# A change to a kernel

A Trainium2 kernel in raw Bass for eight cores. Each change is traced through the code before it is run; then its result is given, and at the end why.

## The inputs

From the reference program:

~~~python
kernel_name = 'mk_seq_postln_d1_jaxref_2048_4ccf0b'
~~~

The reference program's inputs, by name, type and shape, before any split over the cores:

~~~text
L0_attn_hidden_states: float32 [1, 8192, 2048]
L0_attn_wq: float32 [2048, 2048]
L0_attn_bq: float32 [2048]
L0_attn_wk: float32 [2048, 2048]
L0_attn_bk: float32 [2048]
L0_attn_wv: float32 [2048, 2048]
L0_attn_bv: float32 [2048]
L0_attn_wo: float32 [2048, 2048]
L0_attn_bo: float32 [2048]
L0_ffn_w_up: float32 [4096, 2048]
L0_ffn_w_down: float32 [2048, 4096]
~~~

## The kernel

This version passes the check below. Parts that the changes do not touch are left out, as marked.

~~~python
import math
import contextlib
import numpy as np
import concourse.bass as bass
import concourse.mybir as mybir
from concourse.ap import AP
from concourse.bass_utils import run_bass_kernel_spmd
F32 = mybir.dt.float32
BF16 = mybir.dt.bfloat16
F16 = mybir.dt.float16
F8 = mybir.dt.float8e4
AX = mybir.AluOpType
ACT = mybir.ActivationFunctionType
AXL = mybir.AxisListType
S, D, DF = 8192, 2048, 4096
NH, NCORES = 16, 8
T, NT = 1024, 8
NQ = 104
NWIN, QW, KW = 13, 8, 80
GW = NWIN * 128
NCH, NFCH = 16, 32
# ... lines 22 to 26 left out
RND = 12582912.0
RND16 = 1536.0
SBATCH = [(0, 4), (4, 4), (8, 5)]
NXR = 64
XRW = 1792
NREST = 4 * XRW
OWN0 = 7 * 128
NPAIR = 64
class Sig:
    def __init__(self, sem, name, marks):
        self.sem, self.name, self.n = sem, name, 0
        self.marks, self.seen = marks, {}
    def up(self, inst, key=None, by=1):
        inst.then_inc(self.sem, by)
        self.n += by
        if key is not None:
            self.seen[key] = self.n
        return inst
    def dma(self, inst, key=None):
        return self.up(inst, key, 16)
    def __getitem__(self, key):
        return self.marks[self.name, key] if self.marks else 1
def _hadamard(n):
    h = np.array([[1.0]], dtype=np.float32)
    while h.shape[0] < n:
        h = np.block([[h, h], [h, -h]])
# ... lines 53 to 63 left out
def _stage(inputs):
# ... lines 65 to 93 left out
    for c in range(NCORES):
# ... lines 95 to 104 left out
        for h in range(NH):
            for i in range(QW):
                for j in range(10 * i, 10 * i + 10):
                    mask[h * QW + i, 0, j] = ISQD
                    slot = (NWIN - 1) * QW + i
                    if slot < nq and q0 + (NWIN - 1) * KW + j < S:
# ... lines 111 to 114 left out
        m["xt_own"] = np.ascontiguousarray(
            own.reshape(NT, 128, NCH, 128).transpose(0, 3, 2, 1)
            .reshape(NT, 128, D))
        m["xr"] = np.ascontiguousarray(
            xr.reshape(4, XRW, NCH, 128).transpose(2, 0, 3, 1)
            .reshape(NXR, 128, XRW))
# ... lines 121 to 136 left out
def build_program(marks):
# ... lines 138 to 143 left out
    xto_d = din("xt_own", [NT, 128, D])
    xr_d = din("xr", [NXR, 128, XRW])
# ... lines 146 to 152 left out
    wup_d = din("wup", [NFCH, 128, D])
    wdn_d = din("wdn", [NFCH, 128, D])
# ... lines 155 to 165 left out
    with contextlib.ExitStack() as stk:
        ent = stk.enter_context
        def sig(name):
            s = Sig(ent(nc.semaphore(name)), name, marks)
            sigs.append(s)
            return s
        mem = ent(nc.sbuf_tensor("mem", [128, 53184], F32))
        pb = [ent(nc.psum_tensor(f"pb{i}", [128, 512], F32)) for i in range(8)]
        def at(off, cols, dt=F32):
            n = cols * {F32: 4, BF16: 2, F16: 2, F8: 1}[dt] // 4
            v = mem.ap()[:, off // 4: off // 4 + n]
            return v if dt == F32 else v.bitcast(dt)
# ... lines 178 to 181 left out
        raw = [at(R2 + 8192 * i, D) for i in range(3)]
        xpart = at(155648, NXR)
# ... lines 184 to 210 left out
            st_n[0] += n
            return v
        wabs = stat(64)
        smax, ssum, sem_, sdinv, sa = (stat(NWIN) for _ in range(5))
        csv = stat(NH)
        xs1, xs2 = stat(NH), stat(NH)
        wtot, wscale, winv, wtmp = (stat(2) for _ in range(4))
        zsq, zvar, zsd, zr, zu, zmx, hk = (stat(NT) for _ in range(7))
        tmp = stat(16)
        ytmp = stat(16)
# ... lines 221 to 241 stand in the diff
        upr = [at(155648 + 4096 * i, 2 * D, F8) for i in range(3)]
        uprb = [at(155648 + 4096 * i, D, BF16) for i in range(3)]
        hq16 = at(167936, DF, F16)
        TT = at(176128, D)
        rp = [at(184320 + 2048 * i, 512) for i in range(2)]
        HL = 5
        hh = [at(188416 + 2048 * i, 512, BF16) for i in range(HL)]
        hl = [at(188416 + 2048 * i + 1024, 512, BF16) for i in range(HL)]
        dn = [at(65536 + 16384 * i, 8 * D, F8) for i in range(2)]
        yo = [184320, 192512, 155648, 98304, 106496, 114688, 122880, 163840]
        y = [at(o, D) for o in yo]
        mb = at(172032, D)
        ydump = at(180224, D, BF16)
        d_c, d_q, d_bo, d_hh = sig("d_c"), sig("d_q"), sig("d_bo"), sig("d_hh")
# ... lines 256 to 262 stand in the diff
        d_yi = [sig(f"d_yi{i}") for i in range(NT)]
        d_m, d_m7, d_yo = sig("d_m"), sig("d_m7"), sig("d_yo")
        v_x, v_at, a_at, p_at = sig("v_x"), sig("v_at"), sig("a_at"), sig("p_at")
        v_w, a_w, p_w = sig("v_w"), sig("a_w"), sig("p_w")
        v_z, a_z, p_z = sig("v_z"), sig("a_z"), sig("p_z")
        v_f, a_f, p_f = sig("v_f"), sig("a_f"), sig("p_f")
        v_y, a_y, p_y = sig("v_y"), sig("a_y"), sig("p_y")
        def bcast_rows(src, n):
            return AP(src.tensor, src.offset, [[0, n], [1, D]])
        uses = []
        def ring(kind, t, n):
            uses.extend((kind, t, k) for k in range(n))
        ring("b", 0, 4)
# ... lines 276 to 293 stand in the diff
                return 2 * (i // 8), i % 8
            if m >= 4 and m % 2 == 0 and (m - 4) // 2 < 32:
                i = (m - 4) // 2
                return 2 * (i // 8) + 1, i % 8
            return None
        NSTEP = NPAIR + 3
        hb = {}
        for m in range(NSTEP):
            if blocks_at(m):
                hb[blocks_at(m)] = 3 + len(hb) % 3
# ... lines 304 to 307 left out
            a, b = 2 * (q - 1), 2 * (q - 1) + 1
            out = [(a, k) for k in range(9) if k // 2 == s - 2]
            out += [(b, k) for k in range(9) if k == s - 6]
            return out
        def flips_at(m):
            q, s = m // 16, m % 16
            if 1 <= q <= 3 and s in (7, 8):
                return [(2 * (q - 1), 2 * (s - 7) + k) for k in range(2)]
            if 1 <= q <= 3 and s == 15:
                return [(2 * (q - 1) + 1, k) for k in range(2)]
# ... lines 318 to 323 stand in the diff
            if s < 72:
# ... lines 325 to 343 stand in the diff
            [(2, t) for t in range(8)] + [(3, t) for t in range(8)]
        def sync_prog(sp):
            d_q.dma(sp.dma_start(out=xqt[:, :], in_=xq_d))
            d_q.dma(sp.dma_start(out=bqb[0:NQ, :], in_=bcast_rows(bq_d, NQ)),
                    "all")
            d_c.dma(sp.dma_start(out=ident[:, :], in_=ident_d), "id")
            d_c.dma(sp.dma_start(out=bkt[:, :], in_=bk_d))
            d_c.dma(sp.dma_start(out=bvt[:, :], in_=bv_d))
            d_c.dma(sp.dma_start(out=mask[:, :], in_=mask_d), "all")
            for i in range(32):
                if i >= 3:
                    sp.wait_ge(p_at.sem, p_at["w", i - 3])
                src = (wq_d if i < 16 else wk_d)[i % 16 * 128:
                                                 i % 16 * 128 + 128, :]
                d_w[i % 3].dma(sp.dma_start(out=wsl[i % 3][:, :], in_=src), i)
            def keys(w):
# ... lines 360 to 365 left out
                d_xt[w % 2].dma(sp.dma_start(out=xwt[w % 2][:, :],
                                             in_=xwt_d[w]), w)
            def vals(w):
                if w >= 2:
                    sp.wait_ge(p_at.sem, p_at["g", w - 2, 3])
                d_xw[w % 2].dma(sp.dma_start(
# ... lines 372 to 381 left out
            for i in range(32, 35):
                sp.wait_ge(p_at.sem, p_at["w", i - 3])
                d_w[i % 3].dma(sp.dma_start(
# ... lines 385 to 387 left out
            d_bo.dma(sp.dma_start(out=bob[0:NQ, :], in_=bcast_rows(bo_d, NQ)),
                     "all")
            for i in range(35, 64):
                sp.wait_ge(p_at.sem, p_at["w", i - 3])
                src = (wv_d if i < 48 else wo_d)[i % 16 * 128:
                                                 i % 16 * 128 + 128, :]
                d_w[i % 3].dma(sp.dma_start(out=wsl[i % 3][:, :], in_=src), i)
            sp.wait_ge(v_at.sem, v_at["band"])
            d_bp.dma(sp.dma_start(out=band_park, in_=band[0:NQ, :]), "all")
            for m in range(16):
                sp.wait_ge(a_w.sem, a_w["sgn", 0, 2 * m + 1])
                d_pk[m % 3].dma(sp.dma_start(out=wup_park[m],
                                             in_=uprb[m % 3][:, :]), m)
            for m in range(16, NPAIR):
                sp.wait_ge(p_f.sem, p_f["up", m - 3])
# ... lines 403 to 405 left out
                d_up[m % 3].dma(sp.dma_start(out=uprb[m % 3][:, :],
                                             in_=wup_park[m % 16]), m)
            def own(t):
                d_yi[t].dma(sp.dma_start(
                    out=y[t][:, :], in_=x_own[t * 128:(t + 1) * 128, :]), t)
            sp.wait_ge(p_f.sem, p_f["up", NPAIR - 1])
# ... lines 412 to 424 left out
            d_m.dma(sp.dma_start(out=mb[:, :],
                                 in_=bcast_rows(band_park[NQ - 1:NQ, :], 128)),
                    "all")
            sp.wait_ge(v_y.sem, v_y["m", 6])
            d_m7.dma(sp.dma_start(out=mb[0:NQ, :], in_=band_park))
            d_m7.dma(sp.dma_start(
                out=mb[NQ:128, :],
                in_=bcast_rows(band_park[NQ - 1:NQ, :], 128 - NQ)), "all")
            for t in range(NT):
                sp.wait_ge(v_y.sem, v_y["y", t])
                d_yo.dma(sp.dma_start(out=y_out[t * 128:(t + 1) * 128, :],
                                      in_=y[t][:, :]), t)
# ... lines 437 to 464 stand in the diff
            def claim(b):
                if b in seen_by:
                    s, key = seen_by[b]
                    te.wait_ge(s.sem, s[key])
            te.wait_ge(d_q.sem, d_q["all"])
            for cc in range(NCH):
                te.wait_ge(d_w[cc % 3].sem, d_w[cc % 3][cc])
                for ns in range(4):
                    mm = te.matmul(
                        pb[ns][0:NQ, :], xqt[:, cc * NQ:(cc + 1) * NQ],
# ... lines 475 to 610 left out
            p = p_z
            def bank(*use):
                claim(zb[use])
                return zb[use]
# ... lines 615 to 626 left out
            def meanrow():
# ... lines 628 to 630 left out
                for g in range(4):
                    b = bank("m", 0, g)
                    for j in range(4):
                        for ts in range(2):
                            c0 = (4 * g + j) * 128 + NQ
                            mm = te.matmul(
                                pb[b][0:128 - NQ, :],
                                (bh if ts == 0 else bl)[:, c0:c0 + 128 - NQ],
# ... lines 639 to 642 left out
            def had(t, g):
                b = bank("f", t, g)
                if g == 0:
                    te.wait_ge(v_z.sem, v_z["xl", t])
                for j in range(4):
                    c0 = (4 * g + j) * 128
                    for src in (xh[t], xl[t]) + ((bh, bl) if t == 7 else ()):
                        mm = te.matmul(
                            pb[b][:, :], src[:, c0:c0 + 128],
                            hh4[:, j * 512:(j + 1) * 512],
                            start=(j == 0 and src is xh[t]),
                            stop=(t == 7 and j == 3 and src is bl))
                if t < 7:
                    te.wait_ge(v_z.sem, v_z["ml", g])
                    for row in (fmh, fml):
                        mm = te.matmul(
                            pb[b][:, :], onesb[0:1, :],
                            row[0:1, g * 512:(g + 1) * 512],
                            start=False, stop=(row is fml))
                p.up(mm, ("f", t, g))
                seen_by[b] = ((a_z, ("f", t, g)) if g % 2 == 0
                              else (v_z, ("bf", t, g)))
            def flipq(t):
                te.wait_ge(v_z.sem, v_z["q", t])
                for k in range(2):
                    b = bank("q", t, k)
                    out = pb[b].ap().bitcast(F16)
                    for j in range(8):
                        cc = 8 * k + j
                        mm = te.transpose(
                            out[:, j * 128:(j + 1) * 128],
                            q16[:, cc * 128:(cc + 1) * 128],
                            ident16[:, :])
                    p.up(mm, ("xq", t, k))
                    seen_by[b] = (a_z, ("xq", t, k))
            def wsum(m, b):
                claim(b)
                te.wait_ge(v_w.sem, v_w["sum", m])
                p_w.up(te.matmul(pb[b][:, 0:1], ones[:, :], wtot[:, m:m + 1],
                                 start=True, stop=True), m)
# ... lines 683 to 695 stand in the diff
                claim(b)
                if m % 16 == 0:
                    te.wait_ge(a_z.sem, a_z["xq", 2 * q + 1, 1])
                if m < 16:
                    te.wait_ge(a_w.sem, a_w["sgn", 0, 2 * m + 1])
                else:
                    te.wait_ge(d_up[m % 3].sem, d_up[m % 3][m])
                for c in range(2):
                    for cc in range(NCH):
                        c0 = c * D + cc * 128
                        mm = te.matmul(
                            pb[b][:, c * 256:(c + 1) * 256],
                            upr[m % 3][:, c0:c0 + 128],
# ... lines 709 to 712 left out
            def had2(t, g):
# ... lines 714 to 717 left out
                for j in range(4):
                    n, c0 = n0 + j // 2, j % 2 * 256 + t % 2 * 128
                    for ts in range(2):
                        src = (hh if ts == 0 else hl)[n % HL]
                        mm = te.matmul(
                            pb[b][:, :], src[:, c0:c0 + 128],
# ... lines 724 to 730 left out
                te.wait_ge(v_f.sem, v_f["q", t])
                out = pb[b].ap().bitcast(F16)
                for j in range(8):
                    fc = 8 * k + j
                    mm = te.transpose(out[:, j * 128:(j + 1) * 128],
                                      hq16[:, fc * 128:(fc + 1) * 128],
                                      ident16[:, :])
                p_f.up(mm, ("t", t, k))
                seen_by[b] = (a_f, ("hqk", t, k))
# ... lines 740 to 752 stand in the diff
                    flip2(t, k, 6 + k % 2)
                if m == 50:
                    wsum(1, 7)
            for n, (q, t) in enumerate(downs):
                if n == 6:
                    for k in range(4):
                        flip2(6, k, 4 + k)
                if n == 10:
                    for k in range(4):
# ... lines 762 to 766 left out
                for fc in range(NFCH):
                    if fc % 4 == 0 and t == 0:
                        i = 8 * q + fc // 4
                        te.wait_ge(a_w.sem, a_w["sgn", 1, i])
                    c0 = fc * 512
                    mm = te.matmul(
                        pb[b][:, :], hq[t][:, fc * 128:(fc + 1) * 128],
                        dn[q % 2][:, c0:c0 + 512],
                        start=(fc == 0), stop=(fc == NFCH - 1))
                p_y.up(mm, ("dn", q, t))
                seen_by[b] = (v_y, ("e", q, t))
        def vector_prog(ve):
            v_at.up(ve.memset(ones[:, :], 1.0))
            v_at.up(ve.memset(sm[:, :], 0.0))
# ... lines 781 to 789 stand in the diff
                v_x.up(ve.tensor_reduce(
                    wpart[:, w * NCH:(w + 1) * NCH],
                    apx(xwt[w % 2], 0, [[KW, NCH], [1, KW]]), AXL.X,
                    AX.add), ("wr", w))
            add_tiles(0, 8)
            v = v_at
            ve.wait_ge(p_at.sem, p_at["w", 15])
            ve.wait_ge(d_q.sem, d_q["all"])
            for ns in range(4):
                c = slice(ns * 512, (ns + 1) * 512)
# ... lines 800 to 814 left out
            def softmax(bi):
# ... lines 816 to 835 left out
                v.up(ve.tensor_reduce(cut[0], full, AXL.X, AX.max))
# ... lines 837 to 841 left out
                v.up(ve.tensor_reduce(cut[1], full, AXL.X, AX.add))
# ... lines 843 to 872 left out
            v.up(ve.tensor_reduce(
                xs1[:, :], apx(xpart, 0, [[4, NCH], [1, 4]]), AXL.X, AX.add))
            v.up(ve.tensor_reduce(
                xs2[:, :], apx(wpart, 0, [[1, NCH], [NCH, NWIN]]), AXL.X,
# ... lines 877 to 898 left out
            for b in range(4):
                v.up(ve.tensor_copy(csv[:, 4 * b:4 * b + 4],
                                    apx(pb[b].ap(), NQ - 1, [[NQ, 4]])))
            ve.wait_ge(v.sem, v.n)
            for h in range(NH):
                v.up(ve.scalar_tensor_tensor(
                    apx(ctxt, h * NQ, [[QW, NWIN], [1, QW]]),
                    apx(abc, h * QW, [[128, NWIN], [1, QW]]),
                    csv[:, h:h + 1],
# ... lines 908 to 917 stand in the diff
            for ns in range(4):
                c = slice(ns * 512, (ns + 1) * 512)
                v.up(ve.tensor_tensor(band[0:NQ, c], pb[4 + ns][0:NQ, :],
                                      bob[0:NQ, c], AX.add), "band")
            def recip(v, dst, src, scr):
                ve.wait_ge(v.sem, v.n)
                v.up(ve.reciprocal(dst, src))
                ve.wait_ge(v.sem, v.n)
                v.up(ve.tensor_tensor(scr, src, dst, AX.mult))
# ... lines 927 to 929 left out
                v.up(ve.tensor_tensor(dst, dst, scr, AX.mult))
                ve.wait_ge(v.sem, v.n)
            def wsum(m):
                ve.wait_ge(a_w.sem, a_w["abs", m, 31])
                v_w.up(ve.tensor_reduce(wtot[:, m:m + 1],
                                        wabs[:, 32 * m:32 * m + 32],
                                        AXL.X, AX.add), ("sum", m))
            def wscl(m, b):
                c = slice(m, m + 1)
                ve.wait_ge(p_w.sem, p_w[m])
                v_w.up(ve.tensor_scalar(wscale[:, c], pb[b][:, 0:1], WMEAN,
                                        EPS, AX.mult, AX.max), ("tot", m))
# ... lines 942 to 950 stand in the diff
                c0 = 4 * k * 128
                ve.wait_ge(a_z.sem, a_z["bh", k])
                v.up(ve.scalar_tensor_tensor(
                    apx(bl, c0, [[128, 4], [1, NQ]]),
                    apx(pb[zb["b", 0, k]].ap(), 0, [[NQ, 4], [1, NQ]]), 1.0,
                    apx(bh, c0, [[128, 4], [1, NQ]]),
                    AX.bypass, AX.subtract), ("bl", k))
            ve.wait_ge(v.sem, v.n)
            v.up(ve.tensor_copy(apx(bl, NQ, [[128, NCH], [1, 128 - NQ]]),
                                apx(bl, NQ - 1, [[128, NCH], [0, 128 - NQ]])),
                 "bf")
            for g in range(4):
                c = slice(g * 512, (g + 1) * 512)
                ve.wait_ge(a_z.sem, a_z["mh", g])
                v.up(ve.scalar_tensor_tensor(
                    fml[0:1, c], pb[zb["m", 0, g]][0:1, :], 1.0,
                    fmh[0:1, c], AX.bypass, AX.subtract), ("ml", g))
            def bfly(t, g):
                ve.wait_ge(a_z.sem, a_z["f", t, g - 1])
                ve.wait_ge(p_z.sem, p_z["f", t, g])
                if g == 1:
                    ve.wait_ge(v.sem, v.n)
                one = cb[:, g // 2 * 512:g // 2 * 512 + 512]
                two = pb[zb["f", t, g]][:, :]
                o = (g - 1) * 512
                v.up(ve.tensor_tensor(fc_[:, o:o + 512], one, two, AX.add))
                v.up(ve.tensor_tensor(fc_[:, o + 512:o + 1024], one, two,
                                      AX.subtract), ("bf", t, g))
            def bsum(t):
                ve.wait_ge(v.sem, v.n)
                v.up(ve.tensor_tensor(fb[:, 0:1024], fc_[:, 0:1024],
                                      fc_[:, 1024:2048], AX.add))
                v.up(ve.tensor_tensor(fb[:, 1024:2048], fc_[:, 0:1024],
# ... lines 984 to 990 stand in the diff
                                      apply_absolute_value=True))
# ... lines 992 to 997 stand in the diff
                v.up(ve.tensor_scalar(tmp[:, 0:1], zmx[:, c], zr[:, c],
                                      EPS / C1, AX.mult, AX.max))
                recip(v, tmp[:, 1:2], tmp[:, 0:1], tmp[:, 2:3])
                v.up(ve.tensor_scalar(tmp[:, 3:4], tmp[:, 1:2], zr[:, c],
                                      127.0, AX.mult, AX.mult))
                ve.wait_ge(v.sem, v.n)
                if t >= 1:
# ... lines 1005 to 1019 stand in the diff
                ve.wait_ge(v.sem, v.n)
                v.up(ve.tensor_tensor(r, var_, r, AX.mult))
                ve.wait_ge(v.sem, v.n)
                v.up(ve.tensor_tensor(r, r, sd, AX.add))
                ve.wait_ge(v.sem, v.n)
                v.up(ve.tensor_scalar(sd, r, 0.5, None, AX.mult))
                ve.wait_ge(v.sem, v.n)
                v.up(ve.reciprocal(r, sd))
            def scales():
# ... lines 1029 to 1043 left out
            def split(m):
                ve.wait_ge(a_f.sem, a_f["sq", m])
# ... lines 1046 to 1065 left out
            def piece(t, k):
                g = G[t % 4]
                c = slice(t, t + 1)
# ... lines 1069 to 1076 left out
                elif k == 1:
                    v_f.up(ve.tensor_tensor(odd, even, odd, AX.subtract))
                elif k == 2:
# ... lines 1080 to 1083 left out
                elif k == 3:
# ... lines 1085 to 1088 left out
                elif k == 4:
                    v_f.up(ve.tensor_reduce(tmp[:, 8:9], TT[:, :], AXL.X,
                                            AX.max, apply_absolute_value=True))
                elif k == 5:
                    v_f.up(ve.tensor_reduce(tmp[:, 9:11], even, AXL.X, AX.max,
                                            apply_absolute_value=True))
                elif k == 6:
                    v_f.up(ve.tensor_reduce(tmp[:, 11:12], tmp[:, 8:11],
                                            AXL.X, AX.max))
# ... lines 1098 to 1106 left out
                                            AX.mult))
                elif k == 7:
                    if t >= 1:
                        ve.wait_ge(p_f.sem, p_f["t", t - 1, 3])
                    v_f.up(ve.tensor_scalar(
                        apx(hq16, 0, [[2048, 2], [1, 1024]]), even,
                        tmp[:, 15:16], RND16, AX.mult, AX.add), ("fin", t))
                else:
                    v_f.up(ve.tensor_scalar(
                        apx(hq16, 1024, [[2048, 2], [1, 1024]]), tt,
# ... lines 1117 to 1136 stand in the diff
                for t, k in pieces_at(m):
                    piece(t, k)
                if m == 49:
                    wsum(1)
                if m == 51:
                    wscl(1, 7)
                if m >= 56 and m < 64:
                    wround(1, m - 56)
            first(*blocks_at(NSTEP - 1))
            v = v_y
            def evict(n):
                q, t = downs[n]
                c = slice(q * 512, (q + 1) * 512)
# ... lines 1150 to 1159 left out
            wround(1, 8)
            wround(1, 9)
            for k in range(9):
                piece(6, k)
                if k < 3:
                    wround(1, 10 + 2 * k)
                    wround(1, 11 + 2 * k)
# ... lines 1167 to 1189 left out
            for i in range(16, 19):
                wround(1, i)
            for n in range(10, 16):
                evict(n)
                if n >= 13:
                    wround(1, n + 6)
            wround(1, 22)
            wround(1, 23)
            for t in range(NT):
                if t < 4:
                    wround(1, 24 + 2 * t)
                    wround(1, 25 + 2 * t)
# ... lines 1202 to 1212 left out
            def norm(t):
                c = slice(t, t + 1)
# ... lines 1215 to 1239 left out
            for t in range(NT):
                if t + 1 < NT:
                    evict(25 + t)
                norm(t)
        def scalar_prog(se):
            a = a_at
            for h in range(NH):
                for k in range(4):
# ... lines 1248 to 1250 left out
                    a.up(se.activation(
# ... lines 1252 to 1254 left out
                        ACT.Copy), ("gq", h, k))
            def exps(bi):
                w0, nb = SBATCH[bi]
                c = slice(w0 * (KW + 1), (w0 + nb) * (KW + 1))
                se.wait_ge(v_at.sem, v_at["d", bi])
                a.up(se.activation(sm[:, c], sm[:, c], ACT.Exp), ("e", bi))
            def probs(k):
                n = 512 if k < 3 else 128
                se.wait_ge(p_at.sem, p_at["ET", k])
                a.up(se.activation(ets[0:KW, k * 512:k * 512 + n],
                                   pb[2 + k % 2][0:KW, 0:n], ACT.Copy),
                     ("ET", k))
            def mix(bi):
                w0, nb = SBATCH[bi]
                for w in range(w0, w0 + nb):
                    for k in range(4):
                        se.wait_ge(p_at.sem, p_at["g", w, k])
                        a.up(se.activation(
# ... lines 1273 to 1275 left out
                            ACT.Copy), ("g", w, k))
# ... lines 1277 to 1281 left out
            probs(1)
            mix(1)
            probs(2)
            probs(3)
            mix(2)
            for i in range(7):
                n = 256 if i < 6 else 128
                se.wait_ge(p_at.sem, p_at["a", i])
                a.up(se.activation(abc[:, i * 256:i * 256 + n],
                                   pb[i % 2][:, 0:n], ACT.Copy,
# ... lines 1292 to 1309 stand in the diff
                    if j // 2 >= 3 and j % 2 == 0:
                        o = j // 2 - 3
                        se.wait_ge(d_pk[o % 3].sem, d_pk[o % 3][o])
                        se.wait_ge(p_f.sem, p_f["up", o])
                else:
# ... lines 1315 to 1321 stand in the diff
            for k in range(8):
                wabsum(0, k)
            for h in range(NH):
                se.wait_ge(v_at.sem, v_at["cx", h] if h < NH - 1
                           else v_at["cx"])
                c = slice(h * NQ, (h + 1) * NQ)
                a.up(se.activation(ctxt[:, c], ctxt[:, c], ACT.Identity,
# ... lines 1329 to 1339 stand in the diff
                se.wait_ge(p_z.sem, p_z["b", k])
                a.up(se.activation(
                    apx(bh, 4 * k * 128, [[128, 4], [1, NQ]]),
                    apx(pb[zb["b", 0, k]].ap(), 0, [[NQ, 4], [1, NQ]]),
                    ACT.Copy), ("bh", k))
            se.wait_ge(a.sem, a.n)
            a.up(se.activation(apx(bh, NQ, [[128, NCH], [1, 128 - NQ]]),
                               apx(bh, NQ - 1, [[128, NCH], [0, 128 - NQ]]),
                               ACT.Copy), "bf")
            wabsum(0, 9)
            for g in range(4):
                c = slice(g * 512, (g + 1) * 512)
                se.wait_ge(p_z.sem, p_z["m", g])
                a.up(se.activation(fmh[0:1, c], pb[zb["m", 0, g]][0:1, :],
                                   ACT.Copy), ("mh", g))
            wabsum(0, 10)
            wabsum(0, 11)
            def block(t, g):
# ... lines 1358 to 1369 stand in the diff
                se.wait_ge(v_z.sem, v_z["var", t])
                a.up(se.activation(zsd[:, t:t + 1], zvar[:, t:t + 1],
                                   ACT.Sqrt), ("sd", t))
            def ints(t):
                for k in range(2):
                    se.wait_ge(p_z.sem, p_z["xq", t, k])
                    a.up(se.activation(
                        apx(xq[t // 2], 8 * k * 256 + t % 2 * 128,
                            [[256, 8], [1, 128]]),
# ... lines 1379 to 1399 stand in the diff
                    se.wait_ge(v_f.sem, v_f["lo", m - 2])
                    se.wait_ge(a_f.sem, a_f.seen["sq", m - 2])
                a_f.up(se.activation(rp[m % 2][:, :], pb[m % 3][:, :],
                                     ACT.Relu), ("r", m))
                se.wait_ge(a_f.sem, a_f.n)
                a_f.up(se.activation(rp[m % 2][:, :], rp[m % 2][:, :],
                                     ACT.Square), ("sq", m))
            def keep(t, g):
                if t >= 4 and g == 0:
                    se.wait_ge(v_f.sem, v_f["fin", t - 4])
                se.wait_ge(p_f.sem, p_f["h", t, g])
                a_f.up(se.activation(G[t % 4][:, g * 512:(g + 1) * 512],
                                     pb[hb[t, g]][:, :], ACT.Copy),
                       ("g", t, g))
            def ints2(t, k, b):
                se.wait_ge(p_f.sem, p_f["t", t, k])
                a_f.up(se.activation(hq[t][:, k * 1024:(k + 1) * 1024],
                                     pb[b].ap().bitcast(F16), ACT.Copy,
                                     bias=-RND16), ("hqk", t, k))
            for m in range(NSTEP):
                if m < NPAIR:
# ... lines 1421 to 1436 stand in the diff
                    ints2(t, k, 6 + k % 2)
                if 16 <= m < 48:
                    wabsum(1, m - 16)
                if 56 <= m < 64:
                    wsign(1, m - 56)
            for j in range(8, 16):
                wsign(1, j)
            for k in range(4):
                ints2(6, k, 4 + k)
            for k in range(4):
                ints2(7, k, 4 + k)
            for j in range(16, 24):
                wsign(1, j)
            a = a_y
            def sums(t, lo, hi, s, qq, key):
# ... lines 1452 to 1455 left out
                a.up(se.activation(ydump[:, lo:hi], y[t][:, lo:hi],
                                   ACT.Square, accum_out=qq[:, t:t + 1]),
                     (key, t))
            for t in range(NT):
                if t < 4:
                    wsign(1, 24 + 2 * t)
                    wsign(1, 25 + 2 * t)
                se.wait_ge(v_y.sem, v_y["m", t])
                sums(t, 0, 1536, ysa, yqa, "sta")
            for t in range(NT):
# ... lines 1466 to 1471 left out
        block = ent(nc.Block())
        block.sync(sync_prog)
        block.gpsimd(gpsimd_prog)
        block.tensor(tensor_prog)
        block.vector(vector_prog)
        block.scalar(scalar_prog)
    return nc, {(s.name, k): n for s in sigs for k, n in s.seen.items()}
# ... lines 1479 to 1487 left out
~~~

## The check

Each version is built for the chip and then run in the instruction-level simulator with its race detector on. The run must end, and the outputs must be finite and agree with the reference within bounds. A version can fail by a data race, a semaphore race, a deadlock, NaN or inf, wrong values, a read of memory that it has not written, or a refusal by the build. The simulator fills memory that was never written with NaN and refuses most reads of bytes that still belong to an earlier tile.

## Change 1, to the kernel above

~~~diff
--- before.py
+++ after.py
@@ -221,21 +221,23 @@
         ysa, yqa, ysb, yqb = (stat(NT) for _ in range(4))
         o2s = stat(NT)
         negr = stat(1)
-        xh = [at((65536 if t < 4 else 0) + t % 4 * 8192, D, BF16)
+        xh = [at((0 if t < 4 else 65536) + t % 4 * 8192, D, BF16)
               for t in range(NT)]
-        xl = [at((65536 if t < 4 else 0) + t % 4 * 8192 + 4096, D, BF16)
+        xl = [at((0 if t < 4 else 65536) + t % 4 * 8192 + 4096, D, BF16)
               for t in range(NT)]
+        early = [at(8192 * i, D) for i in range(4)]
+        ring7 = early + [raw[1], raw[2], raw[0]]
         xq = [at(32768 + 8192 * q, NCH * 256, BF16) for q in range(4)]
         fb = at(98304, D)
         fc_ = at(106496, D)
         q16 = at(114688, D, F16)
         cb = at(118784, 1024)
-        sqd = at(118784, D, BF16)
+        sqd = at(186368, D, BF16)
         bh = at(122880, D, BF16)
         bl = at(126976, D, BF16)
         fmh = at(176128, D, BF16)
         fml = at(180224, D, BF16)
-        udump = at(57344, D, BF16)
+        udump = at(190464, D, BF16)
         ddump = at(40960, D, BF16)
         hq = [at(8192 * t, DF, BF16) for t in range(NT)]
         G = [at(65536 + 16384 * i, DF) for i in range(4)]
@@ -256,7 +258,7 @@
         d_w = [sig(f"d_w{i}") for i in range(3)]
         d_xt = [sig(f"d_xt{i}") for i in range(2)]
         d_xw = [sig(f"d_xw{i}") for i in range(2)]
-        d_r = [sig(f"d_r{i}") for i in range(3)]
+        d_r = [sig(f"d_r{i}") for i in range(7)]
         d_bp = sig("d_bp")
         d_pk = [sig(f"d_pk{i}") for i in range(3)]
         d_up = [sig(f"d_up{i}") for i in range(3)]
@@ -276,18 +278,12 @@
         ring("m", 0, 4)
         ring("f", 0, 4)
         ring("f", 1, 4)
-        ring("q", 0, 2)
-        ring("f", 2, 4)
-        ring("q", 1, 2)
-        ring("f", 3, 4)
-        ring("q", 2, 2)
-        ring("q", 3, 2)
+        for t in range(2, NT):
+            ring("f", t, 4)
+            ring("q", t - 2, 2)
+        ring("q", NT - 2, 2)
+        ring("q", NT - 1, 2)
         zb = {use: i % 8 for i, use in enumerate(uses)}
-        for t in range(4, NT):
-            for k in range(4):
-                zb["f", t, k] = 6 + k % 2
-            for k in range(2):
-                zb["q", t, k] = 6 + k
         def blocks_at(m):
             if m >= 3 and m % 2 == 1 and (m - 3) // 2 < 32:
                 i = (m - 3) // 2
@@ -318,6 +314,7 @@
             if 2 <= q <= 4 and s == 0:
                 return [(2 * (q - 2) + 1, 2 + k) for k in range(2)]
             return []
+        NLOAD, KEEP0, KEEP1 = 190, 7, 3
         def raw_free(s):
             if s < 64:
                 return v_x, ("x", s)
@@ -325,19 +322,25 @@
                 return a_w, ("abs", 0, s - 64)
             if s < 80:
                 return v_z, ("xl", s - 72)
-            if s < 101:
+            if s < 97:
                 return a_w, ("abs", 0, s - 72)
-            if s < 133:
-                return a_w, ("sgn", 0, s - 101)
-            if s < 162:
-                return a_w, ("abs", 1, s - 133)
-            return a_w, ("sgn", 1, s - 162)
+            if s < 129:
+                return a_w, ("sgn", 0, s - 97)
+            if s < 158:
+                return a_w, ("abs", 1, s - 129)
+            return a_w, ("sgn", 1, s - 158)
         def abs_slot(m, k):
             if m == 0:
                 return 64 + k if k < 8 else 72 + k
-            return 133 + k
+            return 129 + k
         def sgn_slot(m, c):
-            return (101 if m == 0 else 162) + c
+            return (97 if m == 0 else 158) + c
+        def place(s):
+            if s < 97:
+                return 4 + (s - 1) % 3
+            if s < 129:
+                return (s - 97) % 7
+            return 4 + (s - 129) % 3
         downs = [(0, t) for t in range(3)] + [(1, t) for t in range(3)] + \
             [(0, 3), (0, 4), (1, 3), (1, 4)] + \
             [(0, t) for t in range(5, 8)] + [(1, t) for t in range(5, 8)] + \
@@ -437,28 +440,33 @@
             sp.wait_ge(d_yo.sem, d_yo[NT - 1])
         def gpsimd_prog(gp):
             d_hh.dma(gp.dma_start(out=hh4[:, :], in_=hh4_d), "all")
-            for s in range(194):
-                if s >= 3:
-                    sg, key = raw_free(s - 3)
+            last = {}
+            for s in range(NLOAD):
+                k = place(s)
+                if k in last:
+                    sg, key = raw_free(last[k])
                     gp.wait_ge(sg.sem, sg[key])
+                elif k < 4:
+                    gp.wait_ge(p_z.sem, p_z["f", k, 3])
                 if 3 <= s < 13:
                     gp.wait_ge(p_at.sem, p_at["w", min(31, 3 * (s - 3) + 2)])
-                dst = raw[s % 3][:, :]
+                last[k] = s
+                dst = ring7[k][:, :]
                 if s < 64:
-                    dst, src = raw[s % 3][:, 0:XRW], xr_d[s]
+                    dst, src = ring7[k][:, 0:XRW], xr_d[s]
                 elif s < 72:
-                    src = wup_d[(s - 64 + 3) % 32]
+                    src = wup_d[(s - 64 + KEEP0) % 32]
                 elif s < 80:
                     src = xto_d[s - 72]
-                elif s < 101:
-                    src = wup_d[(s - 72 + 3) % 32]
-                elif s < 133:
-                    src = wup_d[s - 101]
-                elif s < 162:
-                    src = wdn_d[(s - 133 + 3) % 32]
+                elif s < 104:
+                    src = wup_d[(s - 72 + KEEP0) % 32]
+                elif s < 129:
+                    src = wup_d[s - 97]
+                elif s < 161:
+                    src = wdn_d[(s - 129 + KEEP1) % 32]
                 else:
-                    src = wdn_d[s - 162]
-                d_r[s % 3].dma(gp.dma_start(out=dst, in_=src), s)
+                    src = wdn_d[s - 158]
+                d_r[k].dma(gp.dma_start(out=dst, in_=src), s)
         def tensor_prog(te):
             p = p_at
             seen_by = {}
@@ -683,13 +691,14 @@
                 seen_by[b] = (v_w, ("tot", m))
             bandflip()
             meanrow()
-            for t in range(4):
+            for t in range(NT):
                 for g in range(4):
                     had(t, g)
-                if t >= 1:
-                    flipq(t - 1)
-            flipq(3)
+                if t >= 2:
+                    flipq(t - 2)
+            flipq(NT - 2)
             wsum(0, 0)
+            flipq(NT - 1)
             p = p_f
             def up_proj(m):
                 q, b = m // 16, m % 3
@@ -740,13 +749,6 @@
             for m in range(NSTEP):
                 if m < NPAIR:
                     up_proj(m)
-                if m < 16:
-                    p, t, r = p_z, 4 + m // 4, m % 4
-                    if r < 2:
-                        had(t, 2 * r)
-                        had(t, 2 * r + 1)
-                    elif r == 3:
-                        flipq(t)
                 if blocks_at(m):
                     had2(*blocks_at(m))
                 for t, k in flips_at(m):
@@ -781,9 +783,10 @@
             v_at.up(ve.memset(negr[:, :], -RND), "consts")
             def add_tiles(lo, hi):
                 for j in range(lo, hi):
-                    ve.wait_ge(d_r[j % 3].sem, d_r[j % 3][j])
+                    k = place(j)
+                    ve.wait_ge(d_r[k].sem, d_r[k][j])
                     v_x.up(ve.tensor_reduce(
-                        xpart[:, j:j + 1], raw[j % 3][:, 0:XRW], AXL.X,
+                        xpart[:, j:j + 1], ring7[k][:, 0:XRW], AXL.X,
                         AX.add), ("x", j))
             def add_window(w):
                 ve.wait_ge(d_xt[w % 2].sem, d_xt[w % 2][w])
@@ -908,10 +911,10 @@
                     apx(pb[h // 4].ap(), h % 4 * NQ, [[QW, NWIN], [1, QW]]),
                     AX.mult, AX.add), ("cx", h) if h < NH - 1 else "cx")
             for t in range(NT):
-                s = 72 + t
+                k = place(72 + t)
                 ve.wait_ge(a_z.sem, a_z["xh", t])
                 v_z.up(ve.scalar_tensor_tensor(
-                    xl[t][:, :], raw[s % 3][:, :], 1.0, xh[t][:, :],
+                    xl[t][:, :], ring7[k][:, :], 1.0, xh[t][:, :],
                     AX.bypass, AX.subtract), ("xl", t))
             ve.wait_ge(d_bo.sem, d_bo["all"])
             ve.wait_ge(p_at.sem, p_at["w", 63])
@@ -942,9 +945,12 @@
                 recip(v_w, winv[:, c], wscale[:, c], wtmp[:, c])
             def wround(m, j):
                 s = sgn_slot(m, j)
-                ve.wait_ge(d_r[s % 3].sem, d_r[s % 3][s])
+                k = place(s)
+                ve.wait_ge(d_r[k].sem, d_r[k][s])
+                if m == 0 and j < KEEP0:
+                    ve.wait_ge(a_w.sem, a_w["abs", 0, 32 - KEEP0 + j])
                 v_w.up(ve.tensor_scalar(
-                    raw[s % 3][:, :], raw[s % 3][:, :], winv[:, m:m + 1], RND,
+                    ring7[k][:, :], ring7[k][:, :], winv[:, m:m + 1], RND,
                     AX.mult, AX.add), ("rnd", m, j))
             v = v_z
             for k in range(4):
@@ -984,7 +990,7 @@
                                       fc_[:, 1024:2048], AX.subtract))
                 ve.wait_ge(v.sem, v.n)
                 v.up(ve.memset(fb[:, 0:1], 0.0), ("fb", t))
-            def quant(t):
+            def peak(t):
                 c = slice(t, t + 1)
                 ve.wait_ge(v.sem, v.n)
                 v.up(ve.tensor_reduce(zmx[:, c], fb[:, :], AXL.X, AX.max,
@@ -992,6 +998,8 @@
                 ve.wait_ge(a_z.sem, a_z["sq", t])
                 v.up(ve.tensor_scalar(zvar[:, c], zsq[:, c], 1.0 / (D * D),
                                       EPS, AX.mult, AX.add), ("var", t))
+            def quant(t):
+                c = slice(t, t + 1)
                 ve.wait_ge(a_z.sem, a_z["sd", t])
                 v.up(ve.reciprocal(zr[:, c], zsd[:, c]))
                 ve.wait_ge(v.sem, v.n)
@@ -1005,15 +1013,24 @@
                     ve.wait_ge(p_z.sem, p_z["xq", t - 1, 1])
                 v.up(ve.tensor_scalar(q16[:, :], fb[:, :], tmp[:, 3:4],
                                       RND16, AX.mult, AX.add), ("q", t))
-            for t in range(4):
-                bfly(t, 1)
-                bfly(t, 3)
-                bsum(t)
+            bfly(0, 1)
+            bfly(0, 3)
+            bsum(0)
+            for t in range(NT):
+                peak(t)
+                if t < NT - 1:
+                    bfly(t + 1, 1)
+                    bfly(t + 1, 3)
+                else:
+                    wsum(0)
+                    wscl(0, 0)
+                    wround(0, 0)
+                    wround(0, 1)
                 quant(t)
-            wsum(0)
-            wscl(0, 0)
-            for j in range(4):
-                wround(0, j)
+                if t < NT - 1:
+                    bsum(t + 1)
+            wround(0, 2)
+            wround(0, 3)
             def newton(v, sd, var_, r):
                 ve.wait_ge(v.sem, v.n)
                 v.up(ve.reciprocal(r, sd))
@@ -1117,20 +1134,13 @@
                         tmp[:, 15:16], RND16, AX.mult, AX.add), ("q", t))
             v = v_z
             for m in range(NSTEP):
+                if m < 14:
+                    wround(0, 2 * m + 4)
+                    wround(0, 2 * m + 5)
                 if m >= 1 and blocks_at(m - 1) and blocks_at(m - 1)[1] >= 4:
                     first(*blocks_at(m - 1))
-                if m < 14:
-                    wround(0, 2 * m + 4)
-                if m < 16 and m % 4 < 2:
-                    bfly(4 + m // 4, 2 * (m % 4) + 1)
                 if m < NPAIR:
                     split(m)
-                if m < 14:
-                    wround(0, 2 * m + 5)
-                if m < 16 and m % 4 == 1:
-                    bsum(4 + m // 4)
-                if m < 16 and m % 4 == 2:
-                    quant(4 + m // 4)
                 if m == 16:
                     ve.wait_ge(v_z.sem, v_z.n)
                     scales()
@@ -1292,18 +1302,20 @@
                                    scale=float(S)), ("a", i))
             def wabsum(m, k):
                 s = abs_slot(m, k)
-                se.wait_ge(d_r[s % 3].sem, d_r[s % 3][s])
-                out = raw[s % 3] if k < 29 else (udump, ddump)[m]
-                if m == 1 and k == 29:
+                slot = place(s)
+                kept = 32 - (KEEP0, KEEP1)[m]
+                se.wait_ge(d_r[slot].sem, d_r[slot][s])
+                out = ring7[slot] if k < kept else (udump, ddump)[m]
+                if m == 1 and k == kept:
                     se.wait_ge(p_f.sem, p_f["up", 31])
-                if k >= 30:
+                if k > kept:
                     se.wait_ge(a_w.sem, a_w.n)
                 a_w.up(se.activation(
-                    out[:, :], raw[s % 3][:, :], ACT.Abs,
+                    out[:, :], ring7[slot][:, :], ACT.Abs,
                     accum_out=wabs[:, 32 * m + k:32 * m + k + 1]),
                     ("abs", m, k))
             def wsign(m, j):
-                s = sgn_slot(m, j)
+                k = place(sgn_slot(m, j))
                 se.wait_ge(v_w.sem, v_w["rnd", m, j])
                 if m == 0:
                     c0, dst = j % 2 * D, upr[j // 2 % 3]
@@ -1315,7 +1327,7 @@
                     c0, dst = j % 8 * D, dn[j // 8 % 2]
                     if j % 8 == 0 and j >= 16:
                         se.wait_ge(p_y.sem, p_y["dn", j // 8 - 2, 7])
-                a_w.up(se.activation(dst[:, c0:c0 + D], raw[s % 3][:, :],
+                a_w.up(se.activation(dst[:, c0:c0 + D], ring7[k][:, :],
                                      ACT.Sign, bias=negr[:, :],
                                      saturate=False),
                        ("sgn", m, j))
@@ -1329,11 +1341,11 @@
                                    bias=bvt[:, h:h + 1]), ("cx", h))
             a = a_z
             for t in range(NT):
-                s = 72 + t
-                se.wait_ge(d_r[s % 3].sem, d_r[s % 3][s])
+                k = place(72 + t)
+                se.wait_ge(d_r[k].sem, d_r[k][72 + t])
                 if t == 0:
                     se.wait_ge(p_at.sem, p_at["w", 47])
-                a.up(se.activation(xh[t][:, :], raw[s % 3][:, :], ACT.Copy),
+                a.up(se.activation(xh[t][:, :], ring7[k][:, :], ACT.Copy),
                      ("xh", t))
             wabsum(0, 8)
             for k in range(4):
@@ -1358,12 +1370,13 @@
                 se.wait_ge(p_z.sem, p_z["f", t, g])
                 if t >= 1 and g == 0:
                     se.wait_ge(v_z.sem, v_z["bf", t - 1, 3])
-                    se.wait_ge(a.sem, a.seen["sq", t - 1])
                 a.up(se.activation(cb[:, g * 256:g * 256 + 512],
                                    pb[zb["f", t, g]][:, :], ACT.Copy),
                      ("f", t, g))
             def square(t):
                 se.wait_ge(v_z.sem, v_z["fb", t])
+                if t >= 1:
+                    se.wait_ge(a.sem, a.seen["sq", t - 1])
                 a.up(se.activation(sqd[:, :], fb[:, :], ACT.Square,
                                    accum_out=zsq[:, t:t + 1]), ("sq", t))
             def root(t):
@@ -1379,21 +1392,24 @@
                         apx(pb[zb["q", t, k]].ap().bitcast(F16), 0,
                             [[128, 8], [1, 128]]),
                         ACT.Copy, bias=-RND16), ("xq", t, k))
-            for t in range(4):
-                block(t, 0)
-                block(t, 2)
+            block(0, 0)
+            block(0, 2)
+            for t in range(NT):
+                square(t)
+                if t < NT - 1:
+                    block(t + 1, 0)
+                    block(t + 1, 2)
+                root(t)
                 if t >= 1:
                     ints(t - 1)
-                wabsum(0, 12 + 5 * t)
-                square(t)
-                wabsum(0, 13 + 5 * t)
-                root(t)
-                for k in range(14 + 5 * t, 17 + 5 * t):
+                for k in range(12 + 3 * t, min(32, 15 + 3 * t)):
                     wabsum(0, k)
-            ints(3)
             se.wait_ge(d_bp.sem, d_bp["all"])
-            for j in range(4):
-                wsign(0, j)
+            wsign(0, 0)
+            wsign(0, 1)
+            ints(NT - 1)
+            wsign(0, 2)
+            wsign(0, 3)
             def relu(m):
                 se.wait_ge(p_f.sem, p_f["up", m])
                 if m >= 2:
@@ -1421,16 +1437,7 @@
                     relu(m)
                 if m < 14:
                     wsign(0, 2 * m + 4)
-                if m < 16 and m % 4 < 2:
-                    block(4 + m // 4, 2 * (m % 4))
-                if m < 14:
                     wsign(0, 2 * m + 5)
-                if m < 16 and m % 4 == 1:
-                    square(4 + m // 4)
-                if m < 16 and m % 4 == 2:
-                    root(4 + m // 4)
-                if m < 16 and m % 4 == 3:
-                    ints(4 + m // 4)
                 if blocks_at(m) and blocks_at(m)[1] < 4:
                     keep(*blocks_at(m))
                 for t, k in flips_at(m):
~~~

### Trace

1. The hunks, in order.
- Buffers: `xh`/`xl` swap halves, so t<4 is at 0..32767 and t>=4 at 65536..98303. New `early` has four 8192-byte slots at 0..32767, and `ring7` = early + raw[1], raw[2], raw[0]. `sqd` moves to 186368 and `udump` to 190464.
- `d_r`: 3 to 7 semaphores.
- Banks: one `uses` ring modulo 8 for all t.
- Load numbering: NLOAD 190, KEEP0 7, KEEP1 3, and new bounds in `raw_free`, `abs_slot` and `sgn_slot`; new `place`.
- GpSimd: load loop over 7 slots with `last`.
- Tensor: all `had`/`flipq` before `up_proj`; `wsum(0, 0)` between `flipq(6)` and `flipq(7)`.
- Vector: indices; `wround` waits on abs for the kept chunks; `quant` split into `peak` and `quant`; interleaved loop.
- Scalar: indices; `sqd` wait moved; interleaved loop; z work leaves the m loop.

2. Chunk numbering. `abs_slot(0,k)` is 64+k for k<8 with source (k+7)%32, then 72+k with source (k+7)%32. All 32 chunks are covered. k=25 is s=97, source 32%32=0; k=31 is s=103, source 6. `sgn_slot(0,j)` = 97+j: s=97..103 hold 0..6, and s=104 takes `wup_d[7]`. For m=1, s=129+k holds (k+3)%32; s=158..160 hold 0..2; s=161 takes `wdn_d[3]`; last is 158+31=189, so NLOAD=190. Closed.

3. Placement. s=0 gives 4+(-1)%3=6, raw[0]; s=1 gives slot 4, raw[1]. Loads 94, 95, 96 sit in slots 4, 5, 6. Loads 97..100 take slots 0..3 and 101..103 take 4..6. s=101 waits `raw_free(94)` = abs(0,22), s=103 waits abs(0,24). s=104 goes to slot 0 and waits sgn(0,0). s=129 goes to slot 4, whose last load is 122, hence sgn(0,25). s=161 goes to slot 6, last load 158, sgn(1,0). Each slot has its own semaphore and its refill waits for the final consumer, so two DMAs never share a count in flight, the case the Trainium skill's DMA page warns of. Closed.

4. Do early slots overwrite live `xh`? Slot k covers exactly `xh[k]` and `xl[k]`. First use waits `gp.wait_ge(p_z.sem, p_z["f", k, 3])`, incremented by the last matmul of `had(k,3)`. Matmuls complete in order by the tensor engine page, so every matmul read of `xh[k]`, `xl[k]` is over, and VectorE's read of `xh[k]` is over too, since `had(k,0)` waited for `v_z["xl", k]`. Closed.

5. Kept chunks have two readers. `kept`=25, so k=25..31 write to `udump`, leaving the slot intact. `wround` for j<7 waits abs(0,25+j) before its in-place write. For m=1, kept=29, and vector `wsum(1)` waits abs(1,31) before any rounding of m=1. Closed.

6. Later users of 0..32767 are `hq[0..3]`. Last early-slot load is s=128 in slot 3, consumed by `wsign(0,31)` at m=13. The first `ints2` is at m=23, after `p_f["t",0,0]`, which depends on later up projections; `up_proj(15)` waits sgn(0,31). Closed. `G[0]`, `G[1]` now lie over `xh[4..7]`; `keep` waits `p_f["h", t, g]`, and the tensor queue runs `had(7)` before any `up_proj`. Closed.

7. `sqd` 186368..190463 overlaps `rp[1]` and `hh[0]`; `udump` 190464..194559 overlaps `hh[1]`, `hh[2]`. Can a late square or abs collide? `root(7)` on scalar waits var(7), which vector issues after waiting sq(7); so `relu(1)` and `split` come later. Vector `wsum(0)` waits abs(0,31), which precedes every `split`. Repeated `sqd` writes wait sq(t-1), repeated `udump` writes wait `a_w.n`. `fml` ends at 184320. The old code ran `relu`/`split` beside z work, so no z buffer lives there. Attention occupants of that range are in omitted lines; however, `square(0)` follows fb(0), behind the vector wait for w(63). Only a band placed there would still be open to its parking DMA; those lines are left out.

8. The first writer of 0..32767 is now `xh[0]` instead of `xh[4]`. Both come after `p_at["w", 47]` and the scalar loop's wait for all `cx`. The old `xh[4..7]` chain added only xl waits, with no p_at wait. The vector `cx` chain was already waited on by scalar. Closed on the printed lines.

9. Banks. Indices: f0 8..11, f1 12..15, f2 16..19, q0 20,21, f3 22..25, q1 26,27, f4 28..31, and so on to f7 46..49, q5 50,51, q6 52,53, q7 54,55. f4,0 reuses q0's bank and claims xq(0,0), done by scalar at t=1. f4,3 reuses f3,1's bank, released by `bfly(3,1)` at vector t=2. f7,0 claims xq(3,0), from scalar t=4, which needs only `had(5)`. q6 claims q4, from scalar t=5. `wsum(0,0)` uses bank 0, last f7,2, released by `block(7,2)` at t=6. `up_proj(0)` claims tot(0), bank 1 claims bf(7,3), bank 2 claims xq(5,0). No conflict and no backward wait.

10. Deadlock at t, middle trip t=3. Vector: peak(3) waits sq(3); scalar `square(3)` waits fb(3), done. Vector bfly(4,*) needs `block(4,0)`, `block(4,2)`, which scalar issues next. `quant(3)` waits sd(3), then xq(2,1): the tensor engine runs `flipq(2)` after `had(4)`, whose banks were released above. `ints(2)` follows. Closed.

11. Deadlock at the tail. Scalar finishes abs(0,31) at t=6 (range 30..31), since loads 97..103 need only f(3,3) and abs(0,24), the latter at t=4. Vector t=7: peak(7), `wsum(0)` passes; `wscl` waits p_w(0). The tensor engine reaches it after `flipq(6)`, which needs q(6), already issued. `wround(0,0)`, `(0,1)` follow, then `quant(7)` waits sd(7) and xq(6,1), both available. Scalar `wsign(0,0)`, `(0,1)`, then `ints(7)` after `flipq(7)`. No cycle.

12. Main loop. `wround(0,2m+5)` needs load 97+2m+5, gated by sgn(0,2m-2), issued by scalar at m-3. `wsign(0,2m+4)` waits up(m-1), present. Wrounds and wsigns reach j=31 at m=13. Closed.

13. Data hazards in the reordered vector code. `bfly(t+1,1)` waits `v.n` before rewriting `fc_`; `bsum(t+1)` waits `v.n` after `quant(t)` read `fb`, and peak(t) has waited for scalar's read. `cb` no longer shares with `sqd`; `block(t+1,0)` waits bf(t,3). `q16` waits xq(t-1,1). `xq[3]` no longer shares with `udump`. Removing `p = p_z` from the m loop leaves p at `p_f`, after the last `flipq`. Closed.

14. No fault is found. The riskiest new accesses are the early-slot DMAs, closed by the wait on `p_z["f", k, 3]`, and the moved dumps, closed by sq(7) and abs(0,31). What remains is the unseen attention layout near 186368. A pass is forecast.

Verdict before the run: it passes the check (chance of passing: 83 in 100).

### Result

The version passed the check. It also gave the right result on a Trainium2 chip.

## Why change 1 passed

A near version failed with a data race:

~~~text
RaceCondition: Single-core race (core 0)
WRITE(mem) without proper synchronization with prior op READ(mem) that updates d_bp to 16, but this WRITE only waited on d_bp >= 0. The prior op is SDMA packets on HWDGE queue of SP (qSPDynamicHW) engines 0,1,2,3,4,5,6,7,8,9,10,11,12 (#97 on engine 0).
Prior Instruction I-243 :  SP DMACopy out=[dt.float32@band_park_set:[[2048, 104], [1, 2048]]] in=[dt.float32@mem_set+41600:[[53184, 104], [1, 2048]]] queue=qSPDynamicHW mode=Copy oob_is_err=True cce_op=AluOpType.bypass single_packet=False ant_dge_precooked=True  update:S[d_bp]+=16
[cut]
~~~

From that version to this one:

~~~diff
--- before.py
+++ after.py
@@ -233,10 +233,10 @@
         q16 = at(114688, D, F16)
         cb = at(118784, 1024)
-        sqd = at(172032, D, BF16)
+        sqd = at(186368, D, BF16)
         bh = at(122880, D, BF16)
         bl = at(126976, D, BF16)
         fmh = at(176128, D, BF16)
         fml = at(180224, D, BF16)
-        udump = at(167936, D, BF16)
+        udump = at(190464, D, BF16)
         ddump = at(40960, D, BF16)
         hq = [at(8192 * t, DF, BF16) for t in range(NT)]
~~~

The easiest place to break was the new home of the two dump buffers. The change sets `sqd = at(186368, D, BF16)` and `udump = at(190464, D, BF16)`. Together they end at byte 194560.

The near version put them at 172032 and 167936. Its message shows the park DMA reading `mem_set+41600` with a row step of 53184. Taken as float32 elements, that is byte 166400, so `band` covers 166400 to 174591. The old `udump` lay wholly inside it, and the old `sqd` shared 172032 to 174591.

`square(0)` waits for `v_z["fb", t]` and the abs passes wait for `d_r`. The scalar queue waits on `d_bp` only later, before `wsign(0, 0)`. A dump write could therefore meet the SDMA read, hence "only waited on d_bp >= 0". The writer is likely `square(0)`; the message does not name it.

The rule comes from the message and the DMA page: the DMA's full completion count shows that it is finished, and a partial count does not. The new addresses avoid `band`. They share bytes with `rp[1]` and the first `hh`/`hl` slots, but `peak(7)` waits for sq(7) and `wsum(0)` for abs(0, 31) before any `split`. Scalar's own `relu(1)` follows `root(7)`, which waits for var(7).

The trace in hindsight. The forecast was right. Step 7 decided it: the dumps' last uses precede `relu(1)` and every `split`, and it named the parking DMA of the band as the open hazard. Step 7 rested on left-out lines for the layout near 186368; the message's offset now places `band` at 166400 to 174591, clear of both dumps, and the pass settles the remaining doubt about earlier tenants there. Step 8 rested on the printed lines only for the earlier use of 0 to 32767, and the pass settles that as well. The bank indices of step 9 and the slots of step 3 recount as written.

To carry over. When a scratch output moves to another address, compute its byte range against every buffer that an outgoing DMA may still be reading, and find a wait on that DMA's full count before the first write, or show that the ranges are disjoint.
